# A change to a kernel

A Trainium2 kernel in raw Bass. Each change is traced through the code before it is run; then its result is given, and at the end why.

## The inputs

From the reference program:

~~~python
kernel_name = 'mk_adaln_d2_jaxref_r8_ca90e5'
~~~

The reference program's inputs, by name, type and shape:

~~~text
L0_attn_hidden_states: float32 [8, 256, 128]
L0_attn_Wq: float32 [128, 128]
L0_attn_bq: float32 [128]
L0_attn_Wv: float32 [128, 128]
L0_attn_bv: float32 [128]
L0_attn_anomaly_matrix: float32 [128, 128]
L0_ffn_router_w: float32 [128, 8]
L0_ffn_router_b: float32 [8]
L0_ffn_sw1: float32 [128, 256]
L0_ffn_sb1: float32 [256]
L0_ffn_sw2: float32 [256, 128]
L0_ffn_sb2: float32 [128]
L0_ffn_rw1: float32 [8, 128, 256]
L0_ffn_rb1: float32 [8, 256]
L0_ffn_rw2: float32 [8, 256, 128]
L0_ffn_rb2: float32 [8, 128]
L0_c: float32 [8, 128]
L0_wmod: float32 [128, 768]
L1_attn_Wq: float32 [128, 128]
L1_attn_bq: float32 [128]
L1_attn_Wk: float32 [128, 128]
L1_attn_bk: float32 [128]
L1_attn_Wv: float32 [128, 128]
L1_attn_bv: float32 [128]
L1_attn_temperature: float32 [16, 1, 1]
L1_ffn_gate_w: float32 [8, 128]
L1_ffn_w_gate: float32 [8, 128, 176]
L1_ffn_w_up: float32 [8, 128, 176]
L1_ffn_w_down: float32 [8, 176, 128]
L1_ffn_sw_gate: float32 [128, 176]
L1_ffn_sw_up: float32 [128, 176]
L1_ffn_sw_down: float32 [176, 128]
L1_ffn_shared_gate_w: float32 [1, 128]
L1_c: float32 [8, 128]
L1_wmod: float32 [128, 768]
~~~

## The kernel

This version passes the check below. Parts that the changes do not touch are left out, as marked.

~~~python
from contextlib import ExitStack
import concourse.bass as bass
from concourse import mybir
D = 128
B, S = 8, 256
TOK = B * S
NT = TOK // D
TPB = S // D
NP = B // 2
TPP = NT // NP
PT = TOK // NP
E = 8
H0 = 256
C0 = H0 // D
H1 = 176
F1 = (E + 1) * H1
C1 = -(-F1 // D)
FP = C1 * D
HEADS, DH = 16, 8
HPG = 4
NG = B * HEADS // HPG
GPB = HEADS // HPG
GPP = NG // NP
GT = HPG * DH * 2
KVR = 4
LAG = 4
STEPS0 = (E + 1) * C0
EPS = 1e-5
def two_block_adaln(nc, a, out, scratch):
    fp32, fp32r = mybir.dt.float32, mybir.dt.float32r
    bf16, u32 = mybir.dt.bfloat16, mybir.dt.uint32
    ACT, ALU, AX = mybir.ActivationFunctionType, mybir.AluOpType, mybir.AxisListType
    with ExitStack() as ctx:
        def sb(name, shape, dt=fp32):
            return ctx.enter_context(nc.sbuf_tensor(name, shape, dt))
        def sem(name):
            return ctx.enter_context(nc.semaphore(name))
        X = sb("X", [128, NT, D])
        SC = sb("SC", [128, NT, D])
        AO = SC
        XT = sb("XT", [128, TOK])
        XH = sb("XH", [128, 2, PT], fp32r)
        XL = sb("XL", [128, 2, PT], fp32r)
        qT = sb("qT", [128, TOK])
        with ExitStack() as early:
            def sb_early(name, shape, dt=fp32):
                return early.enter_context(nc.sbuf_tensor(name, shape, dt))
            PR = sb_early("PR", [128, NT, S])
            PRT = sb_early("PRT", [128, B, TPB, S])
            tqT = sb_early("tqT", [128, TOK])
            V = sb_early("V", [128, NT, D])
# ... lines 52 to 54 left out
        EX = sb("EX", [128, 3, HPG, 2 * S])
        VS = sb("VS", [128, 2, GPP, S], fp32r)
        KS = sb("KS", [128, 2, GPP, S], fp32r)
        HH = tqT
# ... lines 59 to 67 left out
        with ExitStack() as first:
            stage0 = first.enter_context(nc.sbuf_tensor("stage0", [128, 2 * STEPS0 * D], fp32))
        with ExitStack() as between:
            EX3 = between.enter_context(nc.sbuf_tensor("EX3", [128, HPG, 2 * S], fp32))
        hidh = sb("hidh", [128, 3, PT], fp32r)
        hidl = sb("hidl", [128, 3, PT], fp32r)
        O = sb("O", [128, 2, GPB, S])
        def ex1(g, j):
            return EX[:, g % 4, j, :] if g % 4 < 3 else EX3[:, j, :]
# ... lines 77 to 86 left out
        WH = sb("WH", [128, 3 * FP], fp32r)
        WL = sb("WL", [128, 3 * FP], fp32r)
# ... lines 89 to 91 left out
        sel0f = yT[0:3 * E, :, :].rearrange("p r n -> p (r n)"); sel0 = sb("sel0", [3 * E, E * D], bf16)
# ... lines 93 to 104 left out
        RP = 2 * TPP
# ... lines 106 to 109 left out
        W = sb("W", [128, RP, E + 1]); res = sb("res", [128, RP, E + 1])
        WP = sb("WP", [128, RP, 3 * (E + 1)], bf16)
        WPT = sb("WPT", [3 * (E + 1), 2, PT], bf16)
# ... lines 113 to 119 left out
        P = ctx.enter_context(nc.psum_tensor("P", [128, 8, PT], fp32))
        names = ["ld_c", "ld_b", "ld_w0", "ld_f0", "ld_w1", "ld_r1", "ld_m1", "silu_done", "identb_done",
# ... lines 122 to 124 left out
                 "s0_ps", "nm0_ready", "p0_ready", "pt_ps", "pt_sb", "c0_ps", "c0_read", "x0_ready",
                 "w0_high", "w0_low", "zeroed", "stage_loaded", "w1_high", "w1_low",
                 "xh_ready", "xl_ready", "r_ps", "rd_ready", "rex_ready", "w_ready", "wt_ps", "wt_sb",
                 "up_ps", "act_ready", "bc_ps", "bc_read", "high_ready", "low_ready", "down_done",
# ... lines 129 to 142 left out
        def per_partition(v, n):
            return v.rearrange("(p n) -> p n", n=n)
        def tiles(p):
            return range(TPP * p, TPP * p + TPP)
        def half(p):
            return slice(TPP * (p % 2), TPP * (p % 2) + TPP)
        def summed(n):
            return min(n, NP) * STEPS0 + max(n - NP, 0) * C1
        def cols(p):
            return slice(PT * p, PT * p + PT)
        N_LD = {"ld_c": 3, "ld_m1": 2, "ld_b": 9, "ld_w0": 7, "ld_f0": 4, "ld_w1": 6, "ld_r1": 2}
        @block.sync
        def _(sp):
            def load(dst, src, name):
                sp.dma_start(dst, src).then_inc(s[name], 16)
# ... lines 158 to 168 left out
            load(iota[:, :], a["iota"].partition_broadcast(128), "ld_b")
            load(sel0f[:, :], a["sel0"], "ld_b")
            load(sel1f.bitcast(fp32), a["sel1"], "ld_b")
            load(rb0[:, :], a["L0_ffn_router_b"].partition_broadcast(128), "ld_b")
            load(ub0[:, :, :], a["ub0T"].rearrange("p (e c) -> p e c", c=C0), "ld_b")
            load(sb2[:, :], per_partition(a["L0_ffn_sb2"], 1), "ld_b")
            for n in range(3):
# ... lines 176 to 182 left out
            load(b1v[:, :], a["L1_attn_bv"].partition_broadcast(128), "ld_w0")
            ups = stage0[:, 0:STEPS0 * D].rearrange("p (e h) -> p e h", e=E + 1)
            downs = stage0[:, STEPS0 * D:].rearrange("p (e c d) -> p e c d", e=E + 1, c=C0)
            load(ups[:, 0:E, :], a["L0_ffn_rw1"].rearrange("e d h -> d e h"), "ld_f0")
            load(ups[:, E, :], a["L0_ffn_sw1"], "ld_f0")
# ... lines 188 to 197 left out
            def load_experts_1(w):
                sp.wait_ge(s["zeroed"], w + 1)
                if w < 2:
# ... lines 201 to 203 left out
                    sp.dma_start(stage1[:, E * H1:F1], a[shared]).then_inc(s["stage_loaded"], 16)
                else:
                    n = E * H1 // D
                    down = stage1.rearrange("p (c d) -> p c d", d=D)
# ... lines 208 to 213 left out
            def kv_store(p):
                for t in tiles(p):
                    sp.wait_ge(s["kvs_ready"], t + 1)
                    sp.dma_start(scratch["kv"][:, t * D:(t + 1) * D, :].rearrange("o p c -> p o c"),
                                 kvs[:, t % KVR, :, :].bitcast(fp32)).then_inc(kv_out[t % KVR], 16)
            def kv_load(p, stored_pairs):
                for r in range(KVR):
                    sp.wait_ge(kv_out[r], 16 * TPP * stored_pairs // KVR)
                if p >= 2:
                    sp.wait_ge(s["s1_ps"], HPG * GPP * (p - 1))
                for dst, parts in ((VS, (0, 1, 0)), (KS, (2, 2, 3))):
                    for j in range(HPG):
                        for n, o in enumerate(parts):
                            src = scratch["kv"][o, cols(p), :].rearrange(
                                "(g j d h) c -> j d g (h c)", j=HPG, d=DH, h=2)[j]
                            sp.dma_start(dst[32 * j + DH * n:32 * j + DH * n + DH, p % 2, :, :].bitcast(fp32), src
                                         ).then_inc(kv_in[p], 16)
            def attention_out(b):
                sp.wait_ge(s["o1_ready"], GPB * (b + 1))
                for j in range(HPG):
                    dst = scratch["ao"][b * S:(b + 1) * S, :].rearrange(
                        "(g j d h) c -> j d g (h c)", j=HPG, d=DH, h=2)[j]
                    sp.dma_start(dst, O[32 * j:32 * j + DH, b % 2, :, :]).then_inc(ao_out[b], 16)
                sp.wait_ge(ao_out[b], 16 * HPG)
                sp.dma_start(AO[:, TPB * b:TPB * b + TPB, :],
                             scratch["ao"][b * S:(b + 1) * S, :].rearrange("(t p) c -> p t c", p=128)
                             ).then_inc(ao_in[b], 16)
# ... lines 241 to 264 left out
        def _(pool):
            nc.gpsimd.memset(mhalf[:, :], -0.5).then_inc(s["pool_const"], 1)
            nc.gpsimd.memset(phalf[:, :], 0.5).then_inc(s["pool_const"], 1)
            nc.gpsimd.memset(ones[:, :], 1.0).then_inc(s["pool_const"], 1)
            pool.wait_ge(s["pool_const"], 3)
            def root(k, p):
                pool.wait_ge(s[f"ve_ready{k}"], p + 1)
                ts = slice(TPP * p, TPP * p + TPP)
                nc.gpsimd.tensor_tensor(rstd[:, k, ts], ve[:, k, ts], mhalf[:, 0:TPP], ALU.pow
                                        ).then_inc(s[f"rstd_ready{k}"], 1)
            def norm(p):
                pool.wait_ge(s["ss_ready"], p + 1)
                ts = slice(TPP * p, TPP * p + TPP)
                nc.gpsimd.tensor_tensor(nrm[:, ts], ss[:, ts], phalf[:, 0:TPP], ALU.pow
                                        ).then_inc(s["nrm_ready"], 1)
            def add_attention0(b):
                pool.wait_ge(s["c0_read"], b + 1)
                ts = slice(TPB * b, TPB * b + TPB)
                nc.gpsimd.tensor_tensor(X[:, ts, :], X[:, ts, :], ctmp[:, b % 2, :, :], ALU.add
                                        ).then_inc(s["x0_ready"], 1)
            def low_weights(n):
                pool.wait_ge(s["w0_high"], n + 1)
                c = slice(4 * D * n, 4 * D * n + 4 * D)
                nc.gpsimd.tensor_tensor(WL[:, c], stage0[:, c], WH[:, c].bitcast(fp32), ALU.subtract
                                        ).then_inc(s["w0_low"], 1)
            def low_input(l, p):
                n = NP * l + p
                pool.wait_ge(s["xh_ready"], n + 1)
                nc.gpsimd.tensor_tensor(XL[:, p % 2, :], XT[:, cols(p)], XH[:, p % 2, :].bitcast(fp32), ALU.subtract
                                        ).then_inc(s["xl_ready"], 1)
            root(0, 0)
            root(0, 1)
            root(0, 2)
            norm(0)
            root(0, 3)
            for p in range(1, NP):
                norm(p)
            for n in range(3):
                low_weights(n)
            for b in range(B):
                if b + 3 <= B:
                    low_weights(b + 3)
                if b == B - 1:
                    low_input(0, 0)
                add_attention0(b)
                if b == 2:
                    root(1, 0)
                if b == 4:
                    root(1, 1)
            def low_part(u, source):
                pool.wait_ge(s["high_ready"], u + 1)
                if u >= 3:
                    pool.wait_ge(s["down_done"], u - 2)
                nc.gpsimd.tensor_tensor(hidl[:, u % 3, :], source, hidh[:, u % 3, :].bitcast(fp32), ALU.subtract
                                        ).then_inc(s["low_ready"], 1)
            for u in range(NP * STEPS0):
                p, i = divmod(u, STEPS0)
                low_part(u, act_out[:, u % 3, :] if i >= E * C0 else hidf0[:, u % 4, :])
                if p + 1 < NP and i == 5:
                    low_input(0, p + 1)
                if p >= 1 and i == 8:
                    root(2, p - 1)
                if p + 2 < NP and i == 4:
                    root(1, p + 2)
            def clear(w):
                if w == 0:
                    pool.wait_ge(s["down_done"], summed(NP))
                    pool.wait_ge(s["low_ready"], NP * STEPS0)
                else:
                    pool.wait_ge(s["w1_low"], 4 * w)
                if w < 2:
                    nc.gpsimd.memset(stage1[:, F1:FP], 0.0).then_inc(s["zeroed"], 1)
                else:
                    nc.gpsimd.memset(stage1[:, FP - D:FP], 0.0).then_inc(s["zeroed"], 1)
            def split(w, q):
                pool.wait_ge(s["stage_loaded"], 16 * (2, 4, 7)[w])
                c = slice(q * FP // 4, (q + 1) * FP // 4)
                d = slice(w * FP + q * FP // 4, w * FP + (q + 1) * FP // 4)
                nc.gpsimd.tensor_copy(WH[:, d], stage1[:, c]).then_inc(s["w1_high"], 1)
                pool.wait_ge(s["w1_high"], 4 * w + q + 1)
                nc.gpsimd.tensor_tensor(WL[:, d], stage1[:, c], WH[:, d].bitcast(fp32), ALU.subtract
                                        ).then_inc(s["w1_low"], 1)
            def queries(g):
                pool.wait_ge(s["rz_ready"], g + 1)
                pool.wait_ge(s["q1_sb"], g // GPP + 1)
                if g >= 2:
                    pool.wait_ge(s["c1_ps"], g - 1)
                q = qT[:, GT * g:GT * g + GT].rearrange("p (j d h) -> p j d h", j=HPG, d=DH)
                for h in range(2):
                    last = nc.gpsimd.tensor_tensor(
                        qs4[:, g % 2, :, h, :, :],
                        q[:, :, :, h].unsqueeze(2).broadcast_to([128, HPG, HPG, DH]),
                        rz1[:, g % 4, :, h].unsqueeze(2).unsqueeze(3).broadcast_to([128, HPG, HPG, DH]), ALU.mult)
                last.then_inc(s["qs_ready"], 1)
            def attention_residual(b):
                ts = slice(TPB * b, TPB * b + TPB)
                pool.wait_ge(ao_in[b], 16)
                nc.gpsimd.tensor_tensor(AO[:, ts, :], AO[:, ts, :],
                                        mrow1[:, b, :].unsqueeze(1).broadcast_to([128, TPB, D]), ALU.mult
                                        ).then_inc(s["gated"], 1)
                pool.wait_ge(s["gated"], b + 1)
                nc.gpsimd.tensor_tensor(X[:, ts, :], X[:, ts, :], AO[:, ts, :], ALU.add).then_inc(s["x1_ready"], 1)
            clear(0)
            for g in range(NG):
# ... lines 369 to 380 left out
                for p in range(2):
# ... lines 382 to 384 left out
                    if i == 19:
                        low_input(1, p)
            for n in range(NP * C1):
                p, i = divmod(n, C1)
                low_part(NP * STEPS0 + n, hidf[:, n % 2, :])
                if p == 0 and i in (2, 4, 6, 8):
                    attention_residual(3 + i // 2)
                if p in (1, 2) and i == 3:
                    low_input(1, p + 1)
                if p in (0, 1) and i == 8:
                    root(3, p + 2)
        @block.vector
        def _(dve):
            v = nc.vector
            step = [0]
            def link(ins):
                step[0] += 1
                ins.then_inc(s["v_step"], 1)
                dve.wait_ge(s["v_step"], step[0])
            def guard(dst, gate, tmp):
                v.tensor_scalar(tmp, gate, 0.0, 2.0, ALU.is_ge, ALU.mult)
                link(v.scalar_tensor_tensor(out=gate, in0=gate, scalar=-1.0, in1=gate, op0=ALU.mult, op1=ALU.max))
                link(v.tensor_scalar(gate, gate, 0.25, None, ALU.max))
                return v.scalar_tensor_tensor(out=dst, in0=tmp, scalar=-1.0, in1=gate,
                                              op0=ALU.add, op1=ALU.mult)
            def pair(p):
                return slice(TPP * p, TPP * p + TPP)
            def ln_stats(k, p, half=None):
                ts = {None: tiles(p), 0: tiles(p)[0:2], 1: tiles(p)[2:4]}[half]
                if k == 1:
                    dve.wait_ge(s["x0_ready"], 2 * p + (1 if half == 0 else 2))
                if k == 3:
                    dve.wait_ge(s["x1_ready"], 2 * p + (1 if half == 0 else 2))
                for t in ts:
                    last = v.bn_stats(st[:, t, :], X[:, t, :])
# ... lines 420 to 427 left out
            def ln_apply(k, p, half=None):
                dve.wait_ge(s[f"rstd_ready{k}"], p + 1)
                if k >= 1:
                    dve.wait_ge(s[f"xt_ps{k - 1}"], p + 1)
                for t in {None: tiles(p), 0: tiles(p)[0:2], 1: tiles(p)[2:4]}[half]:
                    last = v.tensor_scalar(SC[:, t, :], X[:, t, :], mv[:, k, t, 0:1],
                                           rstd[:, k, t:t + 1], ALU.subtract, ALU.mult)
                if half != 0:
                    last.then_inc(s[f"xn_ready{k}"], 1)
            def router_logits(l, p):
                n, n9, ts = NP * l + p, E + l, half(p)
                dve.wait_ge(s["r_ps"], n + 1)
                R = P[:, MISC, 0:TPP * n9].rearrange("p (t e) -> p t e", e=n9)
                if l == 0:
                    link(v.tensor_tensor(lg[:, ts, 0:E], R, rb0[:, :].unsqueeze(1).broadcast_to([128, TPP, E]), ALU.add))
                else:
                    link(v.tensor_copy(lg[:, ts, :], R))
                link(v.reduce_max(nmr[:, ts], lg[:, ts, 0:E], AX.X))
# ... lines 446 to 450 left out
            def router_weights(l, p, part):
                n, n9, ts = NP * l + p, E + l, half(p)
                if part == 0:
# ... lines 454 to 457 left out
                    if l == 0:
                        v.reduce_sum(tden[:, ts], ex[:, ts, 0:E], AX.X)
                    else:
                        v.tensor_scalar(res[:, ts, E], ex[:, ts, E], 1.0, None, ALU.add)
                        v.reduce_sum(tden[:, ts], top[:, ts, 0:2], AX.X)
# ... lines 463 to 487 left out
            def gate_experts(l, p):
                n = NP * l + p
                dve.wait_ge(s["down_done"], summed(n + 1))
                if n >= 2:
                    dve.wait_ge(s["z_ps"], n - 1)
                bank = bank_y0[p] if l == 0 else bank_y1
                for h in range(2):
                    b = 2 * p + h
                    last = v.tensor_scalar(yT[:, n % 2, h * S:(h + 1) * S], P[:, bank, h * S:(h + 1) * S],
                                           sb2[:, :] if l == 0 else 0.0, mcol[:, l, 5, b:b + 1], ALU.add, ALU.mult)
                last.then_inc(s["y_sb"], 1)
            def add_experts(l, p):
                n = NP * l + p
                dve.wait_ge(s["z_ps"], n + 1)
                v.tensor_tensor(X[:, pair(p), :], X[:, pair(p), :],
                                P[:, MISC, :].rearrange("p (t d) -> p t d", d=D), ALU.add
                                ).then_inc(s["z_read"], 1)
                dve.wait_ge(s["z_read"], n + 1)
# ... lines 506 to 520 left out
            def modulation(l):
                dve.wait_ge(s["mod_ps"], l + 1)
                v.tensor_copy(mcol[:, l, :, :], P[:, bank_mod[l], 0:6 * B].rearrange("p (m b) -> p m b", m=6)
                              ).then_inc(s["mod_sb"], 1)
                dve.wait_ge(s["mod_sb"], l + 1)
                for m in (1, 4):
                    last = v.tensor_scalar(mcol[:, l, m, :], mcol[:, l, m, :], 1.0, None, ALU.add)
                last.then_inc(s["mod_done"], 1)
                guard(mcol[:, l, 2:6:3, :], mcol[:, l, 2:6:3, :], gtmc[:, :, :]).then_inc(s["gates_ready"], 1)
                dve.wait_ge(s["gates_ready"], l + 1)
            def squares_sum(p):
                dve.wait_ge(s["ss_ps"], p + 1)
                v.tensor_copy(ss[:, pair(p)], P[:, bank_ss[p], 0:TPP]).then_inc(s["ss_ready"], 1)
            def norms(p):
                dve.wait_ge(s["nrm_ready"], p + 1)
                link(v.tensor_scalar(rn[:, pair(p)], nrm[:, pair(p)], 1e-9, None, ALU.add))
                link(v.reciprocal(rn[:, pair(p)], rn[:, pair(p)]))
                if p >= 2:
                    dve.wait_ge(s["rn_ps"], p - 1)
                v.tensor_tensor(dg[:, p % 2, :, :], ident[:, :].unsqueeze(1).broadcast_to([128, TPP, D]),
                                rn[:, pair(p)].unsqueeze(2).broadcast_to([128, TPP, D]), ALU.mult
                                ).then_inc(s["dg_ready"], 1)
            def unit_input(p):
                dve.wait_ge(s["rn_ps"], p + 1)
                v.tensor_tensor(XT[:, cols(p)], XT[:, cols(p)], P[:, bank_rn[p], :], ALU.mult
                                ).then_inc(s["xt_sb0"], 1)
            def values(p):
                dve.wait_ge(s["v0_ps"], p + 1)
                v.tensor_tensor(V[:, pair(p), :],
                                P[:, bank_v0[p], :].rearrange("p (t d) -> p t d", d=D),
                                b0v[:, :].unsqueeze(1).broadcast_to([128, TPP, D]), ALU.add).then_inc(s["v0_sb"], 1)
            def maxima0(b):
                dve.wait_ge(s["s0_ps"], b + 1)
                ts = slice(TPB * b, TPB * b + TPB)
                link(v.reduce_max(nm0[:, ts], P[:, bank_s0(b), :].rearrange("p (i t) -> p i t", i=TPB), AX.X))
                v.tensor_scalar(nms0[:, ts], nm0[:, ts], -(D ** -0.5), None, ALU.mult).then_inc(s["nm0_ready"], 1)
# ... lines 557 to 570 left out
            def statistics0(p):
                dve.wait_ge(ld_x[p], 16)
                ln_stats(0, p)
# ... lines 574 to 628 left out
            for u in range(NP * STEPS0):
                p, i = divmod(u, STEPS0)
                if i < E * C0:
                    dve.wait_ge(s["bc_ps"], p * E + i // C0 + 1)
                    dve.wait_ge(s["act_ready"], u + 1)
                    if u >= 4:
# ... lines 635 to 665 left out
            def maxima(g, h):
                bank = bank_s1(g, 2 * h)
                dve.wait_ge(s["s1_ps"], HPG * g + 2 * h + 2)
                v.tensor_reduce(nm1[:, g % 4, 2 * h:2 * h + 2, :],
                                P[:, bank:bank + 2, :].rearrange("p j (h s) -> p (j h) s", h=2),
                                AX.X, ALU.max, negate=True).then_inc(s["nm1_ready"], 1)
            def denominators(g):
                dve.wait_ge(s["e1_ready"], HPG * (g + 1))
                if g >= 4:
                    dve.wait_ge(s["qs_ready"], g - 3)
                v.reciprocal(rz1[:, g % 4, :, :], Z1[:, g % 4, :, :]).then_inc(s["rz_ready"], 1)
            def outputs(g):
                b = g // GPB
                dve.wait_ge(s["c1_ps"], g + 1)
                if b >= 2 and g % GPB == 0:
                    dve.wait_ge(ao_out[b - 2], 16 * HPG)
                v.tensor_copy(O[:, b % 2, g % GPB, :], P[:, BANK_C1, 0:S]).then_inc(s["o1_ready"], 1)
# ... lines 683 to 719 left out
            outputs(NG - 1)
            base = NP * STEPS0
            for n in range(NP * C1):
                p, i = divmod(n, C1)
# ... lines 724 to 729 left out
                if n >= 2:
                    dve.wait_ge(s["low_ready"], base + n - 1)
                v.tensor_tensor(hidf[:, n % 2, :], gu[:, n % 2, :], P[:, bank_bc(n), :],
                                ALU.mult).then_inc(s["bc_read"], 1)
                if p in (1, 2):
# ... lines 735 to 738 left out
                    if i in (6, 8, 9, 10):
                        router_weights(1, p + 1, (6, 8, 9, 10).index(i))
                if p in (0, 1) and i in (5, 7):
                    ln_stats(3, p + 2, i // 2 - 2)
                if p >= 1:
# ... lines 744 to 750 left out
        def _(act):
# ... lines 752 to 757 left out
            def modulate0(p):
                act.wait_ge(s["xt_ps0"], p + 1)
                act.wait_ge(s["mod_done"], 1)
                for h in range(2):
                    b = 2 * p + h
                    last = sc.activation(XT[:, b * S:(b + 1) * S], P[:, bank_xt0[p], h * S:(h + 1) * S],
                                         ACT.Identity, bias=mcol[:, 0, 0, b:b + 1], scale=mcol[:, 0, 1, b:b + 1])
                last.then_inc(s["hh_ready"], 1)
                act.wait_ge(s["hh_ready"], 2 * p + 1)
                sc.activation(HH[:, cols(p)], XT[:, cols(p)], ACT.Square).then_inc(s["hh_ready"], 1)
            def high_weights(n):
                c = slice(4 * D * n, 4 * D * n + 4 * D)
                sc.activation(WH[:, c], stage0[:, c], ACT.Copy).then_inc(s["w0_high"], 1)
            def queries0(p):
                act.wait_ge(s["q0_ps"], p + 1)
                sc.activation(qT[:, cols(p)], P[:, bank_q0[p], :], ACT.Identity, bias=b0q[:, :]).then_inc(s["q0_sb"], 1)
            def anomaly_queries(p):
                act.wait_ge(s["tq_ps"], p + 1)
                sc.activation(tqT[:, cols(p)], P[:, bank_tq[p], :], ACT.Copy).then_inc(s["tq_sb"], 1)
            def gate_rows(h):
                act.wait_ge(s["gate_ps"], h + 1)
                sc.activation((mrow0, mrow1)[h // 2][:, 4 * (h % 2):4 * (h % 2) + 4, :],
                              P[:, bank_gate[h], :].rearrange("p (b d) -> p b d", d=D), ACT.Copy
                              ).then_inc(s["gate_sb"], 1)
            def modulate(k, p):
                l, m = ((0, 3), (1, 0), (1, 3))[k - 1]
                act.wait_ge(s[f"xt_ps{k}"], p + 1)
                for h in range(2):
                    b = 2 * p + h
                    last = sc.activation(XT[:, b * S:(b + 1) * S], P[:, MISC, h * S:(h + 1) * S], ACT.Identity,
                                         bias=mcol[:, l, m, b:b + 1], scale=mcol[:, l, m + 1, b:b + 1])
                last.then_inc(s[f"xt_sb{k}"], 1)
            def high_input(l, p):
                act.wait_ge(s[f"xt_sb{(1, 3)[l]}"], p + 1)
                if p >= 2:
                    act.wait_ge(s[("up_ps", "u_ps")[l]], (p - 1) * (STEPS0, C1)[l])
                sc.activation(XH[:, p % 2, :], XT[:, cols(p)], ACT.Copy).then_inc(s["xh_ready"], 1)
            def router_exp(l, p):
                act.wait_ge(s["rd_ready"], NP * l + p + 1)
                sc.activation(ex[:, half(p), 0:E + l], ld[:, half(p), 0:E + l], ACT.Exp).then_inc(s["rex_ready"], 1)
            def weights_out(l, p):
                n, r = NP * l + p, 3 * (E + l)
                act.wait_ge(s["wt_ps"], n + 1)
                sc.activation(WPT[0:r, p % 2, :], P[0:r, MISC, 0:PT // 2].bitcast(bf16), ACT.Copy
                              ).then_inc(s["wt_sb"], 1)
            for p in range(NP):
                modulate0(p)
                if p == 2:
                    act.wait_ge(s["ld_b"], 16 * N_LD["ld_b"])
                    sc.activation(sel0[:, :], sel0f, ACT.Copy).then_inc(s["sel_done"], 1)
                    sc.activation(sel1[:, :], sel1f.bitcast(fp32), ACT.Copy).then_inc(s["sel_done"], 1)
            act.wait_ge(s["ld_w0"], 16 * N_LD["ld_w0"])
# ... lines 810 to 835 left out
                if b + 3 <= B:
                    high_weights(b + 3)
                if 2 <= b < B + 2:
                    act.wait_ge(s["pt_ps"], b - 1)
                    sc.activation(PRT[:, b - 2, :, :], P[:, bank_pt(b - 2), :].rearrange("p (j q) -> p j q", j=TPB),
                                  ACT.Copy).then_inc(s["pt_sb"], 1)
                if b == 8:
                    modulate(1, 0)
                    high_input(0, 0)
                if b == 10:
                    router_exp(0, 0)
            def queries_out(p):
                act.wait_ge(s["q1_ps"], p + 1)
                sc.activation(qT[:, cols(p)], P[:, MISC, :], ACT.Identity, bias=b1q[:, :]).then_inc(s["q1_sb"], 1)
            def high_part(u, source):
                if u >= 3:
                    act.wait_ge(s["down_done"], u - 2)
                sc.activation(hidh[:, u % 3, :], source, ACT.Copy).then_inc(s["high_ready"], 1)
            act.wait_ge(s["ld_b"], 16 * N_LD["ld_b"])
            act.wait_ge(s["ld_w1"], 16 * N_LD["ld_w1"])
            def high0(u):
                p, i = divmod(u, STEPS0)
                if i < E * C0:
                    act.wait_ge(s["bc_read"], p * E * C0 + i + 1)
                    high_part(u, hidf0[:, u % 4, :])
                else:
                    act.wait_ge(s["act_ready"], u + 1)
                    high_part(u, act_out[:, u % 3, :])
            for u in range(NP * STEPS0):
                p, i = divmod(u, STEPS0)
                act.wait_ge(s["up_ps"], u + 1)
                if u >= 3:
                    pp, ii = divmod(u - 3, STEPS0)
                    if ii < E * C0:
                        act.wait_ge(s["bc_read"], pp * E * C0 + ii + 1)
                    else:
                        act.wait_ge(s["low_ready"], u - 2)
                sc.activation(act_out[:, u % 3, :], P[:, bank_up(u), :], ACT.Gelu,
                              bias=ub0[:, i // C0, i % C0:i % C0 + 1]).then_inc(s["act_ready"], 1)
                if u == 0:
                    weights_out(0, 0)
                if u >= 1:
                    high0(u - 1)
                if p + 1 < NP:
                    if i == 4:
                        modulate(1, p + 1)
                    if i == 5:
                        high_input(0, p + 1)
                    if i == 8:
                        router_exp(0, p + 1)
                    if i == 16:
                        weights_out(0, p + 1)
                if p >= 1:
                    if i == 13:
                        modulate(2, p - 1)
                    if i == 14:
                        queries_out(p - 1)
            high0(NP * STEPS0 - 1)
            for g in range(NG):
                for j in range(HPG):
                    act.wait_ge(s["nm1_ready"], 2 * g + j // 2 + 1)
                    if g >= 4 and j == 0:
                        act.wait_ge(s["c1_ps"], g - 3)
                    for h in range(2):
                        last = sc.activation(ex1(g, j)[:, h * S:(h + 1) * S],
                                             P[:, bank_s1(g, j), h * S:(h + 1) * S],
                                             ACT.Exp, bias=nm1[:, g % 4, j, h:h + 1], accum_out=Z1[:, g % 4, j, h:h + 1])
                    last.then_inc(s["e1_ready"], 1)
                    if j == HPG - 1:
                        if g == 5:
                            modulate(2, NP - 1)
                        if g == 7:
                            queries_out(NP - 1)
                        if g in (18, 18 + GPP):
                            modulate(3, (g - 18) // GPP)
                            high_input(1, (g - 18) // GPP)
                for p in range(2):
                    i = g - GPP * p
                    if i == 21:
                        router_exp(1, p)
                    if i == 27:
                        weights_out(1, p)
            base = NP * STEPS0
            def high1(n):
                act.wait_ge(s["bc_read"], NP * E * C0 + n + 1)
                high_part(base + n, hidf[:, n % 2, :])
            for n in range(NP * C1):
                p, i = divmod(n, C1)
                act.wait_ge(s["g_ps"], n + 1)
                if n >= 3:
                    act.wait_ge(s["u_read"], n - 2)
                else:
                    act.wait_ge(s["low_ready"], base)
                sc.activation(act_out[:, n % 3, :], P[:, bank_g(n), :], ACT.Silu).then_inc(s["gact_ready"], 1)
# ... lines 930 to 944 left out
        def _(pe):
            mm = nc.tensor.matmul
            reader = {}
            def claim(bank, who, value):
                if bank in reader:
                    pe.wait_ge(*reader[bank])
                reader[bank] = (s[who], value)
            def split_mm(bank, w, m, xh, xl, start, stop):
                mm(P[:, bank, :], WH[:, w:w + m], xh, start=start, stop=False)
                mm(P[:, bank, :], WL[:, w:w + m], xh, start=False, stop=False)
                return mm(P[:, bank, :], WH[:, w:w + m], xl, start=False, stop=stop)
            def modulation(l):
                pe.wait_ge(s["silu_done"], l + 1)
                claim(bank_mod[l], "mod_sb", l + 1)
                for m in range(6):
                    last = mm(P[:, bank_mod[l], m * B:(m + 1) * B], wmod[:, l, m * D:(m + 1) * D],
                              scT[:, l, :], start=True, stop=True)
                last.then_inc(s["mod_ps"], 1)
            def transpose_tokens(k, p, bank):
                pe.wait_ge(s[f"xn_ready{k}"], p + 1)
                claim(bank, f"xt_sb{k}", p + 1)
                for i, t in enumerate(tiles(p)):
                    last = nc.tensor.transpose(P[:, bank, i * D:(i + 1) * D], SC[:, t, :], ident[:, :])
                last.then_inc(s[f"xt_ps{k}"], 1)
            def transpose0(p):
                transpose_tokens(0, p, bank_xt0[p])
                reader[bank_xt0[p]] = (s["hh_ready"], 2 * p + 1)
            def gate_rows(h):
                pe.wait_ge(s["gates_ready"], h // 2 + 1)
                claim(bank_gate[h], "gate_sb", h + 1)
                for i in range(4):
                    last = mm(P[:, bank_gate[h], i * D:(i + 1) * D],
                              mcol[:, h // 2, 2, 4 * (h % 2) + i:4 * (h % 2) + i + 1].broadcast_to([128, 128]),
                              ident[:, :], start=True, stop=True)
                last.then_inc(s["gate_ps"], 1)
            def squares_sum(p):
                pe.wait_ge(s["pool_const"], 3)
                pe.wait_ge(s["hh_ready"], 2 * p + 2)
                claim(bank_ss[p], "ss_ready", p + 1)
                for i, t in enumerate(tiles(p)):
                    last = mm(P[:, bank_ss[p], i:i + 1], HH[:, t * D:(t + 1) * D], ones[:, 0:1], start=True, stop=True)
                last.then_inc(s["ss_ps"], 1)
            def norms(p):
                pe.wait_ge(s["dg_ready"], p + 1)
                claim(bank_rn[p], "xt_sb0", p + 1)
                mm(P[:, bank_rn[p], :], ones[:, :], dg[:, p % 2, :, :].rearrange("p t d -> p (t d)"),
                   start=True, stop=True).then_inc(s["rn_ps"], 1)
            def project_q0(p):
                pe.wait_ge(s["xt_sb0"], p + 1)
                claim(bank_q0[p], "q0_sb", p + 1)
                mm(P[:, bank_q0[p], :], w0q[:, :], XT[:, cols(p)], start=True, stop=True).then_inc(s["q0_ps"], 1)
            def project_v0(p):
                claim(bank_v0[p], "v0_sb", p + 1)
                for i, t in enumerate(tiles(p)):
                    last = mm(P[:, bank_v0[p], i * D:(i + 1) * D], XT[:, t * D:(t + 1) * D], w0v[:, :],
                              start=True, stop=True)
                last.then_inc(s["v0_ps"], 1)
            def anomaly_queries(p):
                pe.wait_ge(s["q0_sb"], p + 1)
                claim(bank_tq[p], "tq_sb", p + 1)
                mm(P[:, bank_tq[p], :], w0a[:, :], qT[:, cols(p)], start=True, stop=True).then_inc(s["tq_ps"], 1)
            def scores0(b):
                pe.wait_ge(s["tq_sb"], b // 2 + 1)
                claim(bank_s0(b), "p0_ready", TPB * (b + 1))
                for i in range(TPB):
                    t = TPB * b + i
                    last = mm(P[:, bank_s0(b), i * S:(i + 1) * S], qT[:, t * D:(t + 1) * D],
                              tqT[:, b * S:(b + 1) * S], start=True, stop=True)
                last.then_inc(s["s0_ps"], 1)
            def transpose_numerators(b):
                pe.wait_ge(s["p0_ready"], TPB * (b + 1))
                claim(bank_pt(b), "pt_sb", b + 1)
                for j in range(TPB):
                    for i in range(TPB):
                        last = nc.tensor.transpose(P[:, bank_pt(b), j * S + i * D:j * S + (i + 1) * D],
                                                   PR[:, TPB * b + i, j * D:(j + 1) * D], ident[:, :])
                last.then_inc(s["pt_ps"], 1)
            def context0(b):
                pe.wait_ge(s["pt_sb"], b + 1)
                pe.wait_ge(s["v0_sb"], b // 2 + 1)
                claim(bank_c0(b), "c0_read", b + 1)
                for i in range(TPB):
                    for j in range(TPB):
                        last = mm(P[:, bank_c0(b), i * D:(i + 1) * D], PRT[:, b, j, i * D:(i + 1) * D],
                                  V[:, TPB * b + j, :], start=(j == 0), stop=(j == TPB - 1))
                last.then_inc(s["c0_ps"], 1)
            def route(l, p):
                n, n9, k = NP * l + p, E + l, (1, 3)[l]
                pe.wait_ge(s[f"xt_sb{k}"], p + 1)
                claim(MISC, "rd_ready", n + 1)
                for i, t in enumerate(tiles(p)):
                    last = mm(P[:, MISC, i * n9:(i + 1) * n9], XT[:, t * D:(t + 1) * D],
                              (rw0, rw1)[l][:, :], start=True, stop=True)
                last.then_inc(s["r_ps"], 1)
            def weights_back(l, p):
                n, n9 = NP * l + p, E + l
                pe.wait_ge(s["w_ready"], n + 1)
                claim(MISC, "wt_sb", n + 1)
                for i, t in enumerate(tiles(p)):
                    last = nc.tensor.transpose(P[0:3 * n9, MISC, 0:PT // 2].bitcast(bf16)[:, i * D:(i + 1) * D],
                                               WP[:, TPP * (p % 2) + i, 0:3 * n9], identb[:, :])
                last.then_inc(s["wt_ps"], 1)
            def tokens_back(l, p):
                n = NP * l + p
                pe.wait_ge(s["y_sb"], n + 1)
                claim(MISC, "z_read", n + 1)
                for i in range(TPP):
                    last = nc.tensor.transpose(P[:, MISC, i * D:(i + 1) * D], yT[:, n % 2, i * D:(i + 1) * D],
                                               ident[:, :])
                last.then_inc(s["z_ps"], 1)
            def project_q(p):
                pe.wait_ge(s["xt_sb2"], p + 1)
                claim(MISC, "q1_sb", p + 1)
                mm(P[:, MISC, :], w1q[:, :], XT[:, cols(p)], start=True, stop=True).then_inc(s["q1_ps"], 1)
            def project_kv(n):
                claim(MISC, "kvs_ready", 2 * n + 2)
                for i in range(2):
                    t = 2 * n + i
                    last = mm(P[:, MISC, i * 2 * D:(i + 1) * 2 * D], XT[:, t * D:(t + 1) * D],
                              w1vk[:, :], start=True, stop=True)
                last.then_inc(s["kv_ps"], 1)
# ... lines 1066 to 1075 left out
            squares_sum(2)
            project_v0(0)
            norms(1)
            anomaly_queries(0)
            squares_sum(3)
            project_q0(1)
            project_v0(1)
            modulation(1)
            for b in range(B + 3):
                if b < B:
                    scores0(b)
                if b == 0:
                    anomaly_queries(1)
                    norms(2)
                if b == 1:
                    project_q0(2)
                    norms(3)
                if b in (0, 1):
                    gate_rows(b)
                if b == 6:
                    gate_rows(2)
                    gate_rows(3)
                if b == 2:
                    project_v0(2)
                if b == 3:
                    project_q0(3)
                if 2 <= b < B + 2:
                    transpose_numerators(b - 2)
                if b in (2, 4):
                    anomaly_queries(1 + b // 2)
                if b == 3:
                    project_v0(3)
                if b >= 3:
                    context0(b - 3)
                if b == 8:
                    transpose_tokens(1, 0, MISC)
                if b == 9:
                    route(0, 0)
            pe.wait_ge(s["identb_done"], 1)
            pe.wait_ge(s["w0_low"], 2 * STEPS0 // 4)
            pe.wait_ge(s["const_done"], 1)
            pe.wait_ge(s["sel_done"], 2)
            pe.wait_ge(s["ld_w1"], 16 * N_LD["ld_w1"])
            def down0(u):
                p, i = divmod(u, STEPS0)
                if i == 0:
                    claim(bank_y0[p], "y_sb", p + 1)
                    for n in range(3):
                        mm(P[:, bank_y0[p], :], dbp[:, n, :], WPT[0:3 * E, p % 2, :], start=(n == 0), stop=False)
                pe.wait_ge(s["high_ready"], u + 1)
                pe.wait_ge(s["low_ready"], u + 1)
                last = split_mm(bank_y0[p], (STEPS0 + i) * D, D, hidh[:, u % 3, :], hidl[:, u % 3, :],
                                False, i == STEPS0 - 1)
                last.then_inc(s["down_done"], 1)
            for u in range(NP * STEPS0):
                p, i = divmod(u, STEPS0)
                if i == 0:
                    pe.wait_ge(s["xl_ready"], p + 1)
                claim(bank_up(u), "act_ready", u + 1)
                split_mm(bank_up(u), i * D, D, XH[:, p % 2, :], XL[:, p % 2, :], True, True
                         ).then_inc(s["up_ps"], 1)
                if u == 0:
                    weights_back(0, 0)
                if i == 0 and p >= 1 or u == 1:
                    pe.wait_ge(s["wt_sb"], p + 1)
                if i % C0 == 0 and 0 < u and i < E * C0 or u == 1:
                    m = p * E + i // C0
                    claim(bank_bc(m), "bc_read", (m + 1) * C0)
                    mm(P[:, bank_bc(m), :], sel0[:, i // C0 * D:(i // C0 + 1) * D], WPT[0:3 * E, p % 2, :],
                       start=True, stop=True).then_inc(s["bc_ps"], 1)
                if u >= LAG:
                    down0(u - LAG)
                if p + 1 < NP:
                    if i == 4:
                        transpose_tokens(1, p + 1, MISC)
                    if i == 7:
                        route(0, p + 1)
                    if i == 16:
                        weights_back(0, p + 1)
                if p >= 1:
                    if i == 5:
                        tokens_back(0, p - 1)
                    if i == 13:
                        transpose_tokens(2, p - 1, MISC)
                    if i == 14:
                        project_q(p - 1)
                    if i == 17:
                        project_kv(2 * p - 2)
                if p >= 2 and i == 1:
                    project_kv(2 * p - 3)
            def scores(g, half):
                p = g // GPP
                if g % GPP == 0:
                    pe.wait_ge(kv_in[p], 16 * 6 * HPG)
                for j in (2 * half, 2 * half + 1):
                    claim(bank_s1(g, j), "e1_ready", HPG * g + j + 1)
                    for h in range(2):
                        last = mm(P[:, bank_s1(g, j), h * S:(h + 1) * S],
                                  KS[32 * j:32 * j + 3 * DH, p % 2, g % GPP, h * D:(h + 1) * D],
                                  VS[32 * j:32 * j + 3 * DH, p % 2, g % GPP, :], start=True, stop=True)
                    last.then_inc(s["s1_ps"], 1)
            def context(g, h):
                if h == 0:
                    claim(BANK_C1, "o1_ready", g + 1)
                    pe.wait_ge(s["qs_ready"], g + 1)
                for j in range(HPG):
                    last = mm(P[32 * j:32 * j + 32, BANK_C1, 0:S],
                              qs4[:, g % 2, j, h, :, :].rearrange("p r d -> p (r d)"),
                              ex1(g, j)[:, h * S:(h + 1) * S], start=(h == 0), stop=(h == 1))
                if h == 1:
                    last.then_inc(s["c1_ps"], 1)
            scores(0, 0)
            down0(NP * STEPS0 - 4)
            down0(NP * STEPS0 - 3)
            scores(0, 1)
            down0(NP * STEPS0 - 2)
            scores(1, 0)
            down0(NP * STEPS0 - 1)
            project_kv(2 * NP - 3)
            for g in range(NG):
                for half in range(2):
                    if g + 1 < NG and (g, half) != (0, 0):
                        scores(g + 1, half)
                    if g >= 2:
# ... lines 1200 to 1221 left out
            def gate_up(n):
                p, i = divmod(n, C1)
                if i == 0:
                    pe.wait_ge(s["xl_ready"], NP + p + 1)
                claim(bank_u(n), "u_read", n + 1)
                split_mm(bank_u(n), FP + i * D, D, XH[:, p % 2, :], XL[:, p % 2, :], True, True).then_inc(s["u_ps"], 1)
                claim(bank_g(n), "gact_ready", n + 1)
                split_mm(bank_g(n), i * D, D, XH[:, p % 2, :], XL[:, p % 2, :], True, True).then_inc(s["g_ps"], 1)
            gate_up(0)
            for half in range(2):
                context(NG - 1, half)
            base = NP * STEPS0
            def down1(n):
                p, i = divmod(n, C1)
                u = base + n
                if i == 0:
                    claim(bank_y1, "y_sb", NP + p + 1)
                pe.wait_ge(s["high_ready"], u + 1)
                pe.wait_ge(s["low_ready"], u + 1)
                last = split_mm(bank_y1, 2 * FP + i * D, D, hidh[:, u % 3, :], hidl[:, u % 3, :],
                                i == 0, i == C1 - 1)
                last.then_inc(s["down_done"], 1)
            for n in range(NP * C1):
# ... lines 1245 to 1247 left out
                if i == 0:
                    pe.wait_ge(s["wt_sb"], NP + p + 1)
                claim(bank_bc(n), "bc_read", NP * E * C0 + n + 1)
                mm(P[:, bank_bc(n), :], sel1[:, i * D:(i + 1) * D], WPT[:, p % 2, :], start=True, stop=True
                   ).then_inc(s["bc_ps"], 1)
                if n >= LAG:
# ... lines 1254 to 1256 left out
                if p in (1, 2):
# ... lines 1258 to 1261 left out
                    if i == 11:
                        weights_back(1, p + 1)
                if p >= 1 and i == 7:
                    tokens_back(1, p - 1)
            for n in range(NP * C1 - LAG, NP * C1):
# ... lines 1267 to 1276 left out
MISC = 7
# ... lines 1278 to 1280 left out
def bank_up(u):
    return u % 3
def bank_bc(m):
    return 3 + m % 2
def bank_s0(b):
    return b % 2
def bank_pt(b):
    return 2 + b % 2
def bank_c0(b):
    return 4 + b % 2
def bank_s1(g, j):
    return 2 * ((2 * g + j // 2) % 3) + j % 2
def bank_g(n):
    return n % 2
def bank_u(n):
    return (2, 6)[n % 2]
_NAMED = ["L0_wmod", "L1_wmod", "L0_attn_anomaly_matrix", "L0_attn_bq", "L0_attn_bv",
# ... lines 1298 to 1301 left out
def kernel(**inputs):
# ... lines 1303 to 1306 left out
    def put(name, array):
        arrays[name] = np.ascontiguousarray(array)
# ... lines 1309 to 1313 left out
    ub = np.concatenate([np.asarray(inputs["L0_ffn_rb1"]), np.asarray(inputs["L0_ffn_sb1"])[None]])
    put("ub0T", ub.reshape((E + 1) * C0, D).T)
    put("tempT", np.repeat(np.asarray(inputs["L1_attn_temperature"]).reshape(2, HEADS // 2), 2 * DH, axis=1).T)
    put("gate_wT", np.asarray(inputs["L1_ffn_gate_w"]).T)
# ... lines 1318 to 1320 left out
    put("sel0", np.tile(np.repeat(np.eye(E, dtype=np.float32), D, axis=1), (3, 1)))
    sel1 = np.tile(np.repeat(np.eye(E + 1, dtype=np.float32), H1, axis=1), (3, 1))
    put("sel1", np.pad(sel1, ((0, 0), (0, FP - F1))))
    nc = bacc.Bacc("TRN2", target_bir_lowering=False, num_devices=1)
    aps = {n: nc.dram_tensor(f"in_{n}", v.shape, mybir.dt.float32, kind="ExternalInput").ap()
           for n, v in arrays.items()}
    out = nc.dram_tensor("out", (TOK, D), mybir.dt.float32, kind="ExternalOutput").ap()
    scratch = {"kv": nc.dram_tensor("kv_parts", (4, TOK, D), mybir.dt.float32, kind="Internal").ap(),
               "ao": nc.dram_tensor("attention_rows", (TOK, D), mybir.dt.float32, kind="Internal").ap()}
# ... lines 1330 to 1333 left out
~~~

## The check

Each version is built for the chip and then run in the instruction-level simulator with its race detector on. The run must end, and the outputs must be finite and agree with the reference within bounds. A version can fail by a data race, a semaphore race, a deadlock, NaN or inf, wrong values, a read of memory that it has not written, or a refusal by the build. The simulator fills memory that was never written with NaN and refuses most reads of bytes that still belong to an earlier tile.

## Change 1, to the kernel above

~~~diff
--- before.py
+++ after.py
@@ -302,10 +302,10 @@
             for n in range(3):
                 low_weights(n)
             for b in range(B):
+                if b == B - 3:
+                    low_input(0, 0)
                 if b + 3 <= B:
                     low_weights(b + 3)
-                if b == B - 1:
-                    low_input(0, 0)
                 add_attention0(b)
                 if b == 2:
                     root(1, 0)
@@ -872,7 +872,7 @@
                         act.wait_ge(s["low_ready"], u - 2)
                 sc.activation(act_out[:, u % 3, :], P[:, bank_up(u), :], ACT.Gelu,
                               bias=ub0[:, i // C0, i % C0:i % C0 + 1]).then_inc(s["act_ready"], 1)
-                if u == 0:
+                if u == 1:
                     weights_out(0, 0)
                 if u >= 1:
                     high0(u - 1)
@@ -1112,12 +1112,14 @@
                 if b == 9:
                     route(0, 0)
             pe.wait_ge(s["identb_done"], 1)
-            pe.wait_ge(s["w0_low"], 2 * STEPS0 // 4)
+            pe.wait_ge(s["w0_low"], -(-STEPS0 // 4))
             pe.wait_ge(s["const_done"], 1)
             pe.wait_ge(s["sel_done"], 2)
             pe.wait_ge(s["ld_w1"], 16 * N_LD["ld_w1"])
             def down0(u):
                 p, i = divmod(u, STEPS0)
+                if u == 0:
+                    pe.wait_ge(s["w0_low"], 2 * STEPS0 // 4)
                 if i == 0:
                     claim(bank_y0[p], "y_sb", p + 1)
                     for n in range(3):
@@ -1134,14 +1136,14 @@
                 claim(bank_up(u), "act_ready", u + 1)
                 split_mm(bank_up(u), i * D, D, XH[:, p % 2, :], XL[:, p % 2, :], True, True
                          ).then_inc(s["up_ps"], 1)
-                if u == 0:
+                if u == 1:
                     weights_back(0, 0)
-                if i == 0 and p >= 1 or u == 1:
+                if i == 0 and p >= 1 or u == 2:
                     pe.wait_ge(s["wt_sb"], p + 1)
-                if i % C0 == 0 and 0 < u and i < E * C0 or u == 1:
-                    m = p * E + i // C0
+                for e in [0, 1] if u == 2 else [i // C0] if i % C0 == 0 and 0 < u and i < E * C0 else []:
+                    m = p * E + e
                     claim(bank_bc(m), "bc_read", (m + 1) * C0)
-                    mm(P[:, bank_bc(m), :], sel0[:, i // C0 * D:(i // C0 + 1) * D], WPT[0:3 * E, p % 2, :],
+                    mm(P[:, bank_bc(m), :], sel0[:, e * D:(e + 1) * D], WPT[0:3 * E, p % 2, :],
                        start=True, stop=True).then_inc(s["bc_ps"], 1)
                 if u >= LAG:
                     down0(u - LAG)
~~~

### Trace

1. The hunks in order.
   - Pool loop over b: `low_input(0, 0)` moves from b=7, after `low_weights`, to b=5, ahead of `low_weights(8)`. It touches XT, XH[0], XL[0], `xh_ready` and `xl_ready`.
   - ACT expert loop: `weights_out(0, 0)` moves from u=0 to u=1. It touches MISC (bank 7), WPT, `wt_ps` and `wt_sb`.
   - PE before the expert loop: the `w0_low` wait drops from 9 to `-(-18 // 4)` = 5. The wait for 9 moves into `down0(0)`.
   - PE expert loop: `weights_back(0, 0)` goes to u=1 and the `wt_sb` wait to u=2. The first two broadcasts (banks 3 and 4) are both issued at u=2.

2. Weight columns. One `low_weights(n)` covers columns 512n to 512n+511. Five of them cover 0..2559. The up matmuls read `WH[:, w:w + m]` and WL at i*128, i up to 17, so the last column is 2303, below 2560. The down matmuls start at (18+0)*128 = 2304 and end at 4607, which needs n=8, count 9. The first of them is issued by `down0(0)` at u=4, behind `pe.wait_ge(s["w0_low"], 2 * STEPS0 // 4)` = 9. WH is covered as well, because `low_weights` begins with `pool.wait_ge(s["w0_high"], n + 1)`. No weight is read early.

3. Does the weaker wait expose an overlay? `stage0` is allocated in `first`, which closes at once, and `hidh`, `hidl` and `O` are allocated after `first` and `between` close. They can therefore lie on stage0. Taking the words from stage0's start, hidh is 0..1535, hidl 1536..3071, and O 3072..5119. ACT's first hidh write is `high0(0)` at u=1, behind `up_ps`, behind PE's `w0_low` wait for 5. Pool's reads of stage0 up to word 2559 are then complete, so all three hidh slots are safe.

4. hidl slot 2 is words 2560..3071, exactly the chunk read by `low_weights(5)`, which the wait for 5 does not cover. The writer is `low_part(2)`, also on Pool. The Trainium skill says that each Q7 core serves the same 16 partitions of every instruction and starts the next when its share is finished. The read and the later write of a partition are on one core, which alone is no wait. But PE's `xl_ready` wait precedes all of this, and `low_input(0, 0)` comes after `low_weights(5..7)` on Pool. Chunk 8, words 4096..4607, is the only one after `low_input`. In this layout only O lies there, and O is first written by `outputs`, long after `down0(0)` has waited for 9. The overlay question closes on the printed allocations.

5. Can the earlier `low_input(0, 0)` block Pool for ever? It waits for `xh_ready` >= 1. At that point Pool has completed `add_attention0(0..4)`, so x0_ready can reach 5, plus root(1,0) and root(1,1). The producer is ACT at b=8: `modulate(1, 0)` then `high_input(0, 0)`. `modulate` needs `xt_ps1`, from PE's `transpose_tokens(1, 0, MISC)` at b=8, which needs `xn_ready1`, from DVE's `ln_apply(1, 0)`.

6. Where on DVE `ln_apply(1, 0)` stands is in left-out lines, but PE order bounds it. PE issues `context0(5)`, then the token transpose, both at b=8, and `context0(6)` only at b=9. The previous code could finish only if DVE reaches `ln_apply(1, 0)` without needing c0_ps = 7. So DVE's reads of contexts 6 and 7 come after it. ctmp has two slots (`ctmp[:, b % 2, :, :]`), so context 5 reuses the slot of 3 and needs x0_ready >= 4. Pool has delivered 5.

7. The same bound is applied to ACT. PE's `route(0, 0)` at b=9 waits `xt_sb1` >= 1 before `context0(7)` at b=10. Hence everything ACT needs up to `modulate(1, 0)` comes before DVE's context 7 read, the first that needs x0_ready >= 6. Context 6 needs 5, which is present. `high_input(0, 0)` waits only for `xt_sb1`, from its own queue. ACT's numerator copy for b=6 needs `pt_ps` 7, issued by PE at b=8 ahead of the transpose. ACT never waits on `w0_low` in the printed lines of this phase.

8. A remaining way to a cycle is a left-out DVE `ln_stats(1, 2)` for its second half, whose wait is x0_ready >= 6, placed before `ln_apply(1, 0)`. `root(1, 2)` is consumed at Pool p=0, i=4 of the expert loop, far later, so nothing printed calls for that placement. This stays a residual on unseen order, not a finding.

9. Data of the moved input. `low_input` reads XT cols(0) and XH[0]. `xh_ready` = 1 follows both `modulate(1, 0)` and the XH copy. XL[0] has no earlier reader. Pool then continues with `low_weights(8)`, whose w0_high = 9 comes from ACT's b=5, already passed.

10. Expert loop, PE against ACT.
   - u=0: PE waits xl_ready 1, writes bank 0, up_ps 1. ACT does Gelu 0, act_ready 1.
   - u=1: PE writes bank 1, up_ps 2, then `weights_back` waits w_ready 1 and gives wt_ps 1. ACT does Gelu 1 (act_ready 2), then `weights_out` (wt_sb 1), then stops in `high0(0)` at bc_read >= 1.
   - u=2: PE claims and writes bank 2, up_ps 3, waits wt_sb 1 (given before ACT's stop), issues m=0 in bank 3 and m=1 in bank 4, bc_ps 2.
   - DVE: items 0 and 1 need bc_ps 1 and act_ready 1, 2; both hold, so bc_read reaches 2. ACT resumes.

   Does w_ready depend on DVE's loop? DVE's item 0 waited for bc_ps before too, and that already needed w_ready. It must come earlier on DVE. No cycle.

11. Next trips. At u=3 the list is empty (3 % 2 = 1) and bank 0 needs act_ready 1. At u=4 bank 1 needs act_ready 2, and e=2 reuses bank 3 behind bc_read 2, which DVE reaches from item 1. Then `down0(0)` needs high_ready 1, low_ready 1 and w0_low 9; Pool passes `low_weights(8)` on its way there. WPT is ready, because wt_sb was awaited at u=2. For p >= 1, i=0 gives [0] with `wt_sb` p+1, and i=2 gives [1], since u differs from 2. The last is i=14, e=7. Each pair issues eight broadcasts, which matches DVE's `p * E + i // C0 + 1`.

12. MISC order stays route(0,0), weights_back(0,0), then transpose_tokens(1,1) at i=4 behind `claim`'s wt_sb 1. ACT's read of bank 7 is finished before PE rewrites it. Banks 3 and 4 are claimed separately, each against its own last reader, so no bank conflict appears. Operand shapes are unchanged: sel0 columns e*128 to e*128+127.

13. Weighing. No printed line yields a race, a missing wait or a wrong index. The riskiest new access is the hidh and hidl reuse of stage0 under the smaller count; it closes with the 2560 columns covered by the wait for 5 and PE's `xl_ready` wait. The riskiest new wait is Pool's at b=5, closed by PE's `context0(6)` and `route(0, 0)` order except for unseen DVE placement. The forecast is a pass.

Verdict before the run: it passes the check (chance of passing: 87 in 100).

### Result

The version passed the check.

## Why change 1 passed

A near version deadlocked:

~~~text
DeadlockException: Deadlock detected!
simulate(): machine quiescent with 14 timeline(s) still parked — deadlock:
  Core 0: PE waits for PL, PL waits for ACT, ACT waits for PE.
  Core 0: PE is stuck at I-4568 (EventSemaphore, just before kernel.py:951): xl_ready (Sem144) is 0 and must be >= 1. PL I-388 (TensorTensor, kernel.py:293) would add 1, but comes 10 instructions after I-371, where PL is stuck; 6 more instructions would add to it.
  Core 0: PL is stuck at I-371 (TensorTensor, kernel.py:316): high_ready (Sem155) is 0 and must be >= 1. AC
~~~

From that version to this one:

~~~diff
--- before.py
+++ after.py
@@ -303,4 +303,6 @@
                 low_weights(n)
             for b in range(B):
+                if b == B - 3:
+                    low_input(0, 0)
                 if b + 3 <= B:
                     low_weights(b + 3)
~~~

The most breakable point is the move of Pool's first `low_input(0, 0)`. PE opens its expert loop with `pe.wait_ge(s["xl_ready"], p + 1)`, which is 1 at u=0. The added `if b == B - 3:` with `low_input(0, 0)` gives that count before Pool enters its own expert loop.

The near version lacks exactly those two lines. Its message shows PE with `xl_ready` at 0, needing 1. Pool is stuck at I-371 on `high_ready` >= 1, the wait in `low_part`. The next increment, I-388, comes 10 instructions later; with "6 more" it makes 7, matching the printed calls left: three for layer 0 and four for layer 1. ACT's wait is cut off in the message; it is likely `up_ps`, which PE gives only after `xl_ready`.

The rule comes from the code and the message: an increment cannot be queued behind a wait that depends on it.

At b=5 the call is early but fed. `xh_ready` comes from ACT after PE's `transpose_tokens(1, 0, MISC)` at b=8, which is issued before `context0(6)`, and the five additions already made satisfy DVE's reuse of `ctmp` up to context 6. Elsewhere, `wt_sb` is awaited at u=2 after `weights_back` at u=1, and `down0(0)` still waits for `w0_low` of 9.

On a chip. No chip run of this version is shown, and a pass in the simulator leaves that open.

The trace in hindsight. The forecast was right. Steps 5 to 7 decided it: Pool's earlier wait needs only work that PE, ACT and DVE can reach with x0_ready at 5, and `low_input(0, 0)` still stands ahead of Pool's expert loop. Step 10 closed the shifted weight transpose and broadcasts. Step 6 inferred the place of `ln_apply(1, 0)` from PE order, since DVE's loop is left out; step 8 left open an `ln_stats(1, 2)` placed before it. The pass settles that no such placement blocks the simulated run. The overlay in steps 3 and 4 rests on the printed allocation order, and the race detector reported nothing there. The trace did not spell out what omitting the call would do.

To carry over. When a producer call is moved within an in-order queue, check that it still stands before every wait on that queue which depends on its increment, and that its own wait can be met from the work already issued at the new place.
